# A change to a kernel

A Trainium2 kernel in raw Bass. Each change is traced through the code before it is run; then its result is given, and at the end why.

## The kernel

This version passes the check below. Parts that the changes do not touch are left out, as marked.

~~~python
from contextlib import ExitStack
import numpy as np
import concourse.bass as bass
from concourse import mybir
F32 = mybir.dt.float32
BF16 = mybir.dt.bfloat16
F16 = mybir.dt.float16
ALU = mybir.AluOpType
ACT = mybir.ActivationFunctionType
AX = mybir.AxisListType
P = 128
B = 2
SEQ = 512
TOK = B * SEQ
D = 256
DC = D // P
NT = TOK // P
TPB = SEQ // P
HD = 16
NH = 16
GH = 4
NG = NH // GH
# ... lines 23 to 25 left out
E = 8
# ... lines 27 to 29 left out
NBLK = (2 * TOK + E * (P - 1)) // P
QUAD = 4
NQUAD = (NBLK + QUAD - 1) // QUAD
NF = 1024
LN_EPS = 1e-5
# ... lines 35 to 41 left out
def build(nc, W, out):
    ctx = ExitStack()
    with ctx:
# ... lines 45 to 48 left out
        X = sb("X", [P, NT, D])
        XN = sb("XN", [P, NT, D])
        XNT = sb("XNT", [P, DC, TOK])
        R1 = sb("R1", [P, 16384])
        W1 = sb("W1", [P, 4864])
# ... lines 54 to 69 left out
        stat = sb("stat", [P, NT, 6])
        mv = sb("mv", [P, NT, 2])
        rstd = sb("rstd", [P, NT])
        mhalf = sb("mhalf", [P, 2 * NT])
# ... lines 74 to 87 left out
        S = R2[:, 4096:6144].rearrange("p (m d) -> p m d", m=NT)
# ... lines 89 to 125 left out
        wqkv23 = W1[:, 4096:4864].rearrange("p (s c n) -> p s c n", s=3, c=DC)
# ... lines 127 to 194 left out
        var_ready, rstd_ready, xn_ready = sem("var_ready"), sem("rstd_ready"), sem("xn_ready")
        xnt_ps, xnt_ready = sem("xnt_ps"), sem("xnt_ready")
# ... lines 197 to 208 left out
        coreb = [{k: sem(f"{k}_{l}") for k in
# ... lines 210 to 212 left out
        wq_in, wk_in, wv_in = sem("wq_in"), sem("wk_in"), sem("wv_in")
        rope_mul, qk_ready, v_ready = sem("rope_mul"), sem("qk_ready"), sem("v_ready")
        ot_ps, ot_sb, out_ps, s_ready = sem("ot_ps"), sem("ot_sb"), sem("out_ps"), sem("s_ready")
        zeroed, rank_ps, slots_ready, owner_ready, scattered = (
            sem(n) for n in ("zeroed", "rank_ps", "slots_ready", "owner_ready", "scattered"))
        xblk_ps, xblk_sb, gu_blk, s_blk, h_blk, hT_ps, hT_sb, y_blk, y_blk_sb = (
            sem(n) for n in ("xblk_ps", "xblk_sb", "gu_blk", "s_blk", "h_blk", "hT_ps", "hT_sb", "y_blk", "y_blk_sb"))
        xblk_in, y_out, picked_in = ([sem(f"{n}_{i}") for i in range(2)] for n in ("xblk_in", "y_out", "picked_in"))
        xb_ready, parts_ready = sem("xb_ready"), sem("parts_ready")
        FFN_SEMS = (("gu_ps", "act", "prod", "h", "y_ps", "f", "g", "mul", "xup"),
                    ("gu_ps", "act", "h", "y_ps", "f", "g", "xup"),
                    ("gu_ps", "act", "y_ps", "f", "g", "mul", "xup"),
                    ("gu_ps", "act", "prod", "part2", "h", "y_ps", "f", "g", "mul"))
        ffn = [{k: sem(f"{k}_{l}") for k in FFN_SEMS[l]} for l in range(4)]
# ... lines 227 to 232 left out
        LN_PAIRS = NT // 2
# ... lines 234 to 236 left out
        KV3_STEPS = {1: ("q", 0), 3: ("k", 0), 4: ("v", 0), 5: ("q", 1), 6: ("k", 1), 7: ("v", 1)}
        TILES = B * TPB
# ... lines 239 to 245 stand in the diff
        PJ2.append(("q", 0, 1, 7))
        for unit in range(NH * B):
            g, w = unit // (GROUP * B), unit % (GROUP * B)
            if w in KV2_UNITS and g + 1 < KV2:
                EVENT2[unit * TPB + 1] = len(PJ2)
                PJ2.append(KV2_UNITS[w] + (g + 1, 7))
            if unit + 3 < NH * B:
                EVENT2[unit * TPB + 3] = len(PJ2)
                PJ2.append(("q", (unit + 3) % B, (unit + 3) // B, 7))
        def nth_qk(e):
            return sum(1 for x in PJ2[:e] if x[0] != "v")
        def nth_v(e):
            return sum(1 for x in PJ2[:e] if x[0] == "v")
        def nth(kind, e):
            return sum(1 for x in PJ2[:e] if x[0] == kind)
        def event_of(kind, b, i):
            return [(x[0], x[1], x[2]) for x in PJ2].index((kind, b, i))
# ... lines 263 to 265 left out
        def _(sp):
            for m in range(NT):
                sp.dma_start(X[:, m, :], W["x"][m]).then_inc(ld["x"], 16)
            n_const = 0
            for t, s in ((identf, "identf"), (identb, "identb"), (mask_qk, "mask_qk"), (mask_kq, "mask_kq"),
# ... lines 271 to 273 left out
                sp.dma_start(dst, W[s]).then_inc(ld["identf" if s == "identf" else "const"], 16)
                n_const += 1
                if s == "identf":
                    sp.dma_start(wqkv0, W["wqkv0"]).then_inc(ld["attn0"], 16)
                    sp.dma_start(wo0, W["wo0"]).then_inc(ld["attn0"], 16)
            assert n_const == N_CONST
            for t, s in ((sg0, "sg0"), (su0, "su0"), (sd0, "sd0")):
                sp.dma_start(t, W[s]).then_inc(ld["ffn0"], 16)
# ... lines 282 to 287 left out
            with sp.Fori(0, NG - 1) as g:
                maxima_rows(g, 1)
                maxima_rows(g + 1, 0)
            maxima_rows(NG - 1, 1)
            sp.wait_ge(out_ps, NT)
            sp.dma_start(wqkv1, W["wqkv1"]).then_inc(ld["attn1"], 16)
            sp.dma_start(wo1, W["wo1"]).then_inc(ld["attn1"], 16)
            sp.dma_start(W1[:, 768:896].bitcast(BF16), W["route_b"]).then_inc(ld["attn1"], 16)
            sp.dma_start(W1[:, 896:1024 + NBLK * E], W["route_f"]).then_inc(ld["attn1"], 16)
            sp.wait_ge(ffn[0]["y_ps"], NT)
            sp.wait_ge(zeroed, 32)
            for t, s in ((egu1, "egu1"), (wda1, "wda1"), (wdb1, "wdb1"), (sgu1, "sgu1"), (sd1, "sd1")):
                sp.dma_start(t, W[s]).then_inc(ld["ffn1"], 16)
            def quad(i):
                return QUAD * i, min(QUAD * i + QUAD, NBLK)
            def block_rows(t, i):
                n0, n1 = quad(i)
                return t[n0 * P:n1 * P, :].rearrange("(n p) d -> p n d", p=P)
            def load_rows(i):
# ... lines 307 to 328 stand in the diff
            sp.dma_start(mask_row, W["mask_row"]).then_inc(ld["ffn2"], 16)
            sp.dma_start(wa, W["wa2"]).then_inc(ld["ffn2"], 16)
            sp.dma_start(wb, W["wb2"]).then_inc(ld["ffn2"], 16)
            sp.dma_start(bout, W["bout2"]).then_inc(ld["ffn2"], 16)
            pj_ps = corea[0]["pj_ps"]
            for e, (kind, b, i, bank) in enumerate(PJ2):
                if b == 0:
                    continue
                if kind == "q" and i + 1 < NH:
                    sp.wait_ge(pj_ps, e + 1)
                    sp.dma_start(wqkv23[:, 0], wq[i + 1]).then_inc(wq_in, 16)
                elif kind == "k" and i + 1 < KV2:
                    sp.wait_ge(pj_ps, e + 1)
                    sp.dma_start(wqkv23[:, 1], wk[i + 1]).then_inc(wk_in, 16)
                elif kind == "v" and i + 1 < KV2:
                    sp.wait_ge(pj_ps, e + 1)
                    sp.dma_start(wqkv23[:, 2], wv[i + 1]).then_inc(wv_in, 16)
            ca = corea[1]
            wq, wk, wv = W["wq3"], W["wk3"], W["wv3"]
            sp.wait_ge(out_ps, NT * 3)
            sp.dma_start(wqkv23[:, 0], wq[0]).then_inc(ca["wqk"], 16)
            sp.dma_start(wqkv23[:, 1], wk[0]).then_inc(ca["wqk"], 16)
            sp.dma_start(wqkv23[:, 2], wv[0]).then_inc(ca["wv"], 16)
            sp.dma_start(wo23, W["wo3"]).then_inc(ld["wo3"], 16)
            sp.wait_ge(ffn[2]["y_ps"], NT)
            sp.wait_ge(ffn[2]["f"], NT + 2)
            sp.dma_start(wa, W["wa3"]).then_inc(ld["ffn3"], 16)
            sp.dma_start(wb, W["wb3"]).then_inc(ld["ffn3"], 16)
            sp.dma_start(bout, W["bout3"]).then_inc(ld["ffn3"], 16)
            with sp.Fori(0, NH - 1) as i:
                sp.wait_ge(ca["pj_ps"], i * 6 + 5)
                sp.dma_start(wqkv23[:, 0], wq[i + 1]).then_inc(ca["wqk"], 16)
                sp.dma_start(wqkv23[:, 1], wk[i + 1]).then_inc(ca["wqk"], 16)
                sp.wait_ge(ca["pj_ps"], i * 6 + 6)
                sp.dma_start(wqkv23[:, 2], wv[i + 1]).then_inc(ca["wv"], 16)
            for m in range(NT):
                sp.wait_ge(fin, m // 2 + 1)
                sp.dma_start(out[m], X[:, m, :]).then_inc(ld["stored"], 16)
            sp.wait_ge(ld["stored"], 16 * NT)
        @block.gpsimd
        def _(pool):
            steps = [0]
            def own(ins):
                steps[0] += 1
                ins.then_inc(pool_step, 1)
                pool.wait_ge(pool_step, steps[0])
# ... lines 375 to 383 stand in the diff
                res = RES[:, 0:(nq + nk) * HD].rearrange("p (h e) -> p h e", e=HD)
                k = res[:, nq:nq + nk].unsqueeze(2).broadcast_to([P, nk, 2, HD])
# ... lines 386 to 394 left out
            def stage_v(l):
                cb = coreb[l]
                pool.wait_ge(v_stored, NT * (l + 1))
                for g in range(NG):
                    for b in range(B):
                        pool.wait_ge(cb["otok_done"], g * B + b + 1)
                        if l == 0:
                            src = R2[:, 0:4096].rearrange("p (m g r) -> p m g r", m=NT, g=NG)
# ... lines 403 to 417 left out
            def gather():
                for i in range(2):
                    pool.wait_ge(y_out[i], 16 * (NQUAD // 2))
# ... lines 421 to 427 left out
            for t, s in ((eg0, "eg0"), (eu0, "eu0"), (ed0, "ed0")):
                pool.dma_start(t, W[s]).then_inc(ld["ffn0cast"], 16)
# ... lines 430 to 432 left out
            pool.dma_start(by_part[:, 12:NBLK], zeros[:, 0:NBLK - 12]).then_inc(zeroed, 16)
# ... lines 434 to 440 left out
            pool.wait_ge(coreb[0]["st_ps"], NG * B * GH * TPB)
# ... lines 442 to 444 left out
            pool.wait_ge(out_ps, NT)
            pool.memset(R2[:, 0:1024], 1.0).then_inc(const_made, 1)
            def rms(b):
# ... lines 448 to 454 left out
                pool.tensor_tensor(qk, qk, half, ALU.pow).then_inc(rms_rstd, 1)
# ... lines 456 to 475 left out
            pool.partition_all_reduce(small[:, 44:48], small[:, 40:44], P,
                                      bass.bass_isa.ReduceOp.add).then_inc(tern_all, 1)
            pool.wait_ge(q_max, 1)
            pool.partition_all_reduce(small[:, 57:58], small[:, 56:57], P,
                                      bass.bass_isa.ReduceOp.max).then_inc(q_all, 1)
# ... lines 481 to 490 stand in the diff
                            ins = tr(PS[k][:, (m * DC + c) * P:(m * DC + c + 1) * P],
                                     XN[:, 2 * k + m, c * P:(c + 1) * P], identf[:, :])
                    ins.then_inc(xnt_ps, 1)
            def router(l, rw, n):
                if l == 0:
                    pe.wait_ge(ld["const"], 16 * (N_CONST - 1))
                pe.wait_ge(xnt_ready, LN_PAIRS * (l + 1))
# ... lines 498 to 521 left out
            def project01(l):
# ... lines 523 to 542 left out
                else:
                    pe.wait_ge(xnt_ready, 2 * LN_PAIRS)
# ... lines 545 to 680 left out
            def out_projection(l, heads, w, n):
# ... lines 682 to 684 left out
                for m in range(NT):
                    if l == 0 and m == 2:
                        pe.wait_ge(comb_sb, 1)
                    if m >= 4:
                        pe.wait_ge(s_ready, NT * l + m - 3)
# ... lines 690 to 692 left out
                    ins.then_inc(out_ps, 1)
                pe.wait_ge(s_ready, NT * l + 6)
# ... lines 695 to 719 left out
            def attention2():
                ca = corea[0]
                def free(e):
                    kind = PJ2[e][0]
                    if kind == "v":
                        pe.wait_ge(v_ready, nth_v(e) + 1)
                    else:
                        pe.wait_ge(rope_mul, nth_qk(e) + 1)
                def project(e):
                    kind, b, i, bank = PJ2[e]
                    same = [x for x in range(e) if PJ2[x][3] == bank]
                    if same:
                        free(same[-1])
                    if kind == "v":
                        pe.wait_ge(wv_in, 16 * (i + 1))
                        ins = v_tiles(PS[bank], b)
                    elif kind == "q":
                        pe.wait_ge(wq_in, 16 * (i + 1))
                        ins = qk_tile(PS[bank], 0, b)
                    else:
                        pe.wait_ge(wk_in, 16 * (i + 1))
                        ins = qk_tile(PS[bank], 1, b)
                    ins.then_inc(ca["pj_ps"], 1)
# ... lines 743 to 749 left out
                def turn(u):
                    pe.wait_ge(ca["p_ready"], u + 1)
# ... lines 752 to 758 stand in the diff
                    b, g = unit % B, unit // B // GROUP
                    pe.wait_ge(ca["pt_sb"], u + 1)
                    pe.wait_ge(v_ready, nth_v(event_of("v", b, g)) + 1)
# ... lines 762 to 774 stand in the diff
                        scores(u + 4)
                    if u in EVENT2:
                        project(EVENT2[u])
                    if u % TPB == TPB - 1:
                        values(u)
            def attention3():
                ca = corea[1]
                nt, npj = TILES, 6
                def project(kind, b, n, wn, ahead=0):
                    bank = PS[6 + n % 2] if ahead else PS[7]
                    pe.wait_ge(ca["wv" if kind == "v" else "wqk"], wn)
                    if ahead == 0 or n >= 1:
                        pe.wait_ge(ca["pj_used"], n + 1 - ahead)
                    ins = v_tiles(bank, b) if kind == "v" else qk_tile(bank, 0 if kind == "q" else 1, b)
                    ins.then_inc(ca["pj_ps"], 1)
                def scores(n0, u, npjd):
                    b = u // TPB % B
                    pe.wait_ge(ca["pj_used"], npjd + 1)
                    pe.wait_ge(ca["e_ready"], n0 + u + 1)
                    score_tile(u, qs[b], ks[b]).then_inc(ca["s_ps"], 1)
                def turn(n0, u):
                    pe.wait_ge(ca["p_ready"], n0 + u + 1)
                    pe.wait_ge(ca["pt_sb"], n0 + u + 1)
                    turn_tile(u).then_inc(ca["pt_ps"], 1)
                def values(n0, u, unit):
                    b = u // TPB % B
                    pe.wait_ge(ca["pt_sb"], n0 + u + 1 + 2)
# ... lines 802 to 824 left out
                pe.wait_ge(xnt_ready, LN_PAIRS * 4)
# ... lines 826 to 871 left out
                            ins = mm(PS[6 + t % 2][:, 0:D], a, w, start=n == 0, stop=n == nm - 1)
                        ins.then_inc(f["y_ps"], 1)
# ... lines 874 to 879 stand in the diff
                    if n >= 2:
                        pe.wait_ge(xblk_sb, n - 1)
                    for c in range(DC):
                        ins = tr(PS[n % 2][:, c * P:(c + 1) * P], xblk[:, n % (2 * QUAD), c * P:(c + 1) * P], identf[:, :])
                    ins.then_inc(xblk_ps, 1)
                def gate_up(n):
                    pe.wait_ge(xblk_sb, n + 1)
                    if n >= 2:
                        pe.wait_ge(h_blk, n - 1)
# ... lines 889 to 893 left out
                def turn_hidden(n):
                    pe.wait_ge(h_blk, n + 1)
                    if n >= 2:
                        pe.wait_ge(hT_sb, n - 1)
                    for j in range(2):
                        ins = tr(PS[4 + n % 2][0:HC, j * P:(j + 1) * P], hblk[n % 2][:, j * HC:(j + 1) * HC], identf[:, :])
                    ins.then_inc(hT_ps, 1)
                def down(n):
# ... lines 902 to 909 stand in the diff
                    ins.then_inc(y_blk, 1)
                owner = {}
                for i in range(NBLK + 3):
                    if i < NBLK:
                        turn_rows(i)
                    if i >= 3:
                        turn_hidden(i - 3)
# ... lines 917 to 929 stand in the diff
                        i = k % 2
                        if k >= 2:
                            pe.wait_ge(f["h"], k - 1)
                        for s in range(2):
                            for c in range(DC):
# ... lines 935 to 943 stand in the diff
                        ins = mm(PS[6 + m % 2][:, 0:D], h1[0:r, n, m * P:(m + 1) * P], sd1[0:r, n, :],
                                 start=n == 0, stop=n == nm - 1)
                    ins.then_inc(f["y_ps"], 1)
            def ffn23(l):
                f = ffn[l]
# ... lines 949 to 951 left out
                with pe.Fori(0, B) as b:
# ... lines 953 to 962 left out
                    for t in range(TPB):
                        pe.wait_ge(f["f"], b * TPB + t + 1)
                        for m in range(8):
# ... lines 966 to 969 left out
                            for s in range(3):
# ... lines 971 to 973 left out
                                    a, w = h3p[:, s, m, t * P:(t + 1) * P], tb[:, m, :]
# ... lines 975 to 992 stand in the diff
                    out_projection(l, OT23, wo23, NH)
                    ffn23(l)
        @block.scalar
        def _(act):
# ... lines 997 to 1004 stand in the diff
                    copy(dst, src).then_inc(xnt_ready, 1)
# ... lines 1006 to 1072 left out
            def attention01(l):
                cb = coreb[l]
                causal = l == 0
                act.sem_inc(cb["pb_ready"], 4)
                def copy_maxima(g, b):
                    act.wait_ge(nm_ps, g * B + b + 1 + 2)
                    act.wait_ge(nm_row[b], 64 * (g + B))
                    copy(MT[b], PS[TURN_BANK][:, :].bitcast(BF16)[0:3 * GH, 0:SEQ]).then_inc(nm_sb, 1)
                def body(g, last):
                    for w in range(B * TPB):
# ... lines 1083 to 1088 left out
                        for h in range(GH):
                            act.wait_ge(cb["st_ps"], (g * (B * TPB) + w) * GH + h + 1)
                            fn(PT[:, w % 2, h, q0:SEQ], PS[SCORE_BANK[h]][:, q0:SEQ], ACT.Exp,
                               scale=HD ** -0.5).then_inc(cb["pb_ready"], 1)
# ... lines 1093 to 1098 left out
            def turn_copy(l):
                for k in range(LN_PAIRS):
                    act.wait_ge(ot_ps, LN_PAIRS * l + k + 1)
# ... lines 1102 to 1104 left out
            def out_copy(l):
                for m in range(NT):
                    act.wait_ge(out_ps, NT * l + m + 1)
                    copy(S[:, m, :], PS[4 + m % 4][:, 0:D]).then_inc(s_ready, 1)
# ... lines 1109 to 1115 left out
            def attention2():
# ... lines 1117 to 1128 left out
                def store_v(e):
                    kind, b, i, bank = PJ2[e]
                    if kind == "v":
                        act.wait_ge(ca["pj_ps"], e + 1)
                        copy(vv2[i % 2][b].rearrange("p j e -> p (j e)"), PS[bank][:, :]).then_inc(v_ready, 1)
                def store_output(unit):
# ... lines 1135 to 1144 stand in the diff
                    if u % TPB == 0 and u > 0:
                        store_output(u // TPB - 1)
                    if u - 1 in EVENT2:
                        store_v(EVENT2[u - 1])
                    store_pt(u)
                store_output(NH * B - 1)
            def attention3():
# ... lines 1152 to 1157 left out
                def exponent(n0, u):
                    act.wait_ge(ca["nm"], n0 + u + 1)
                    act.wait_ge(ca["pt_ps"], n0 + u + 1)
                    exp_tile(u).then_inc(ca["e_ready"], 1)
                def store_pt(n0, u, unit):
                    act.wait_ge(ca["pt_ps"], n0 + u + 1 + 4)
# ... lines 1164 to 1202 left out
            def ffn0():
                f = ffn[0]
                nm_ = 13
                with act.Fori(0, B) as b:
# ... lines 1207 to 1210 left out
                    for t in range(TPB):
                        act.wait_ge(f["f"], b * TPB + t + 1 + 2)
                        act.wait_ge(f["xup"], b * TPB + t + 1)
                        fn(gpost[t % 2], fpost[t % 2], ACT.Silu).then_inc(f["g"], 1)
            def experts1():
                def store_hidden(n):
                    act.wait_ge(hT_ps, n + 1)
                    if n >= 2:
                        act.wait_ge(y_blk, n - 1)
                    copy(hblkT[n % 2], PS[4 + n % 2][0:HC, 0:2 * P]).then_inc(hT_sb, 1)
                def silu(n):
                    act.wait_ge(gu_blk, n + 1)
                    if n >= 2:
                        act.wait_ge(h_blk, n - 1)
                    fn(sblk[n % 2], PS[2 + n % 2][:, 0:IE], ACT.Silu).then_inc(s_blk, 1)
                for i in range(NBLK + 3):
                    if i >= 3:
                        store_hidden(i - 3)
                    if 1 <= i <= NBLK:
                        silu(i - 1)
            def shared1():
                f = ffn[1]
# ... lines 1233 to 1239 left out
                for m in range(NT):
                    act.wait_ge(f["f"], m + 1)
# ... lines 1242 to 1247 stand in the diff
                with act.Fori(0, B) as b:
                    for m in range(8):
# ... lines 1250 to 1258 left out
                    if l == 2:
                        for t in range(TPB):
                            act.wait_ge(f["f"], b * TPB + t + 1 + 2)
                            act.wait_ge(f["xup"], b * TPB + t + 1)
                            fn(gpost[t % 2], fpost16[t % 2], ACT.Silu).then_inc(f["g"], 1)
                if l == 3:
                    for k in range(NT // 2):
                        act.wait_ge(f["f"], 2 + NT + k + 1)
# ... lines 1267 to 1273 stand in the diff
                    project01(l)
# ... lines 1275 to 1280 stand in the diff
                    out_copy(l)
# ... lines 1282 to 1288 stand in the diff
                    out_copy(l)
                    ffn23(l)
        @block.vector
        def _(dve):
            tt, ts, stt, cp = dve.tensor_tensor, dve.tensor_scalar, dve.scalar_tensor_tensor, dve.tensor_copy
            steps = [0]
            def own(ins):
# ... lines 1296 to 1315 stand in the diff
                dve.wait_ge(logit_ps, l + 1)
                if l == 0:
                    dve.wait_ge(ld["const"], 16 * (N_CONST - 1))
                logits = PS[7][:, 0:128].rearrange("p (m e) -> p m e", e=16)[:, :, 0:E]
                own(dve.tensor_reduce(rs[:, 0, :], logits, AX.X, ALU.max))
                tt(rt[:, 0], logits, over_e(rs[:, 0, :]), ALU.subtract).then_inc(logit_sub, 1)
            def probabilities(l):
                dve.wait_ge(logit_exp, 1 if l == 0 else 3)
                own(dve.tensor_reduce(rs[:, 1, :], rt[:, 1], AX.X, ALU.add))
                own(dve.reciprocal(rs[:, 2, :], rs[:, 1, :]))
                own(tt(rt[:, 2], rt[:, 1], over_e(rs[:, 2, :]), ALU.mult))
            def largest(k):
                left = rt[:, 2] if k == 0 else rt[:, 6]
                dsc = desc[:, :].unsqueeze(1).broadcast_to([P, NT, E])
                own(dve.tensor_reduce(rs[:, 3, :], left, AX.X, ALU.max))
                own(tt(rt[:, 3], left, over_e(rs[:, 3, :]), ALU.is_equal))
                own(tt(rt[:, 3], rt[:, 3], dsc, ALU.mult))
                own(dve.tensor_reduce(rs[:, 4, :], rt[:, 3], AX.X, ALU.max))
# ... lines 1334 to 1340 left out
            def chosen():
                tt(comb[:, :, :], rt[:, 4], rt[:, 5], ALU.add).then_inc(comb_ready, 1)
# ... lines 1343 to 1349 left out
            def slots():
# ... lines 1351 to 1372 left out
                cp(owner_i[0:1, :], W1[0:1, 1472:1472 + NBLK]).then_inc(owner_ready, 1)
            def stack_split(l, m, src, nq, nk):
# ... lines 1375 to 1381 left out
                tt(res, src.rearrange("p (h e) -> p h e", e=HD), stk[:, 0:n, 0, :], ALU.subtract).then_inc(res1, 1)
# ... lines 1383 to 1435 left out
            def attention01(l):
# ... lines 1437 to 1439 left out
                dve.sem_inc(cb["otok_done"], 2)
                def normalise(g, b):
# ... lines 1442 to 1444 left out
                    tt(O_tok[:, b * TPB:(b + 1) * TPB, bass.ds(g * (GH * HD), GH * HD)]
                       .rearrange("p t (h e) -> p t h e", e=HD),
                       tk[:, :, :, 0:HD], den[:, :, :].unsqueeze(3).broadcast_to([P, TPB, GH, HD]),
                       ALU.mult).then_inc(cb["otok_done"], 1)
# ... lines 1449 to 1491 left out
            def attention2():
# ... lines 1493 to 1497 left out
                def inverse(u):
# ... lines 1499 to 1502 left out
                    ts(p, p, erec[:, c:c + 1], None, ALU.mult).then_inc(ca["p_ready"], 1)
                def rotate2(e):
                    kind, b, i, bank = PJ2[e]
                    if kind == "v":
                        return
                    n, x, hf = nth_qk(e), PS[bank], DH // 2
                    t, u = rope_t[n % 2], rope_u[n % 2]
                    dve.wait_ge(ca["pj_ps"], e + 1)
                    tt(t, x[:, :], rope2[:, 0, :], ALU.mult)
                    tt(u[0:hf, :], x[hf:, :], rope2[hf:, 1, :], ALU.mult)
# ... lines 1513 to 1520 stand in the diff
                inverse(1)
                for u in range(STEPS2):
# ... lines 1523 to 1526 left out
                    if u in EVENT2:
                        rotate2(EVENT2[u])
            def attention3():
                ca = corea[1]
                nt, npj = TILES, 6
                def maximum(n0, u):
                    dve.wait_ge(ca["s_ps"], n0 + u + 1)
                    max_tile(u).then_inc(ca["nm"], 1)
                def normalise(n0, u):
                    dve.wait_ge(ca["e_ready"], n0 + u + 1 + 4)
# ... lines 1537 to 1539 left out
                    ts(p, p, erec[:, c:c + 1], None, ALU.mult).then_inc(ca["p_ready"], 1)
# ... lines 1541 to 1565 left out
            def ffn0():
# ... lines 1567 to 1570 left out
                dve.sem_inc(f["xup"], 2)
                dve.sem_inc(f["f"], 2)
                with dve.Fori(0, B) as b:
# ... lines 1574 to 1585 left out
                    def update(t):
# ... lines 1587 to 1590 left out
                        tt(X[:, tile, :], X[:, tile, :], gpost[t % 2], ALU.add).then_inc(f["xup"], 1)
                    for t in range(TPB):
                        dve.wait_ge(f["y_ps"], b * TPB + t + 1)
                        tt(fpost[t % 2], PS[6 + t % 2][:, 0:D], XN[:, b * TPB + t, :], ALU.add).then_inc(f["f"], 1)
# ... lines 1595 to 1597 left out
                dve.wait_ge(f["xup"], NT + 2)
            def experts1():
                def store_rows(n):
                    dve.wait_ge(xblk_ps, n + 1)
                    if n >= 2:
                        dve.wait_ge(gu_blk, n - 1)
                    cp(xblkT[n % 2], PS[n % 2][:, 0:2 * P]).then_inc(xblk_sb, 1)
                def hidden(n):
                    dve.wait_ge(s_blk, n + 1)
                    if n >= 2:
                        dve.wait_ge(hT_ps, n - 1)
                    tt(hblk[n % 2], sblk[n % 2], PS[2 + n % 2][:, IE:I2], ALU.mult).then_inc(h_blk, 1)
                def store_y(n):
                    dve.wait_ge(y_blk, n + 1)
                    q = n // QUAD
                    if q >= 2:
                        dve.wait_ge(y_out[q % 2], 16 * (q // 2))
                    cp(yblk[:, n % (2 * QUAD), :], PS[6 + n % 2][:, 0:D]).then_inc(y_blk_sb, 1)
                for i in range(NBLK + 3):
                    if i < NBLK:
                        store_rows(i)
                    if 1 <= i <= NBLK:
                        hidden(i - 1)
                    if i >= 3:
                        store_y(i - 3)
            def shared1():
                f = ffn[1]
                nm = len(SH1)
                def weigh(m):
                    dve.wait_ge(picked_in[m // TPB], 16 * 2 * TPB)
                    own(ts(picked[:, 1, m, :], picked[:, 1, m, :], rs[:, 5, m:m + 1], None, ALU.mult))
                    own(stt(out=picked[:, 0, m, :], in0=picked[:, 0, m, :], scalar=rs[:, 4, m:m + 1], in1=picked[:, 1, m, :],
                            op0=ALU.mult, op1=ALU.add))
                def update(m):
                    dve.wait_ge(f["g"], m + 1)
                    own(tt(gpost[m % 2], gpost[m % 2], S[:, m, :], ALU.mult))
                    tt(X[:, m, :], X[:, m, :], gpost[m % 2], ALU.add).then_inc(f["xup"], 1)
                for k in range(B * nm):
                    n, b = k % nm, k // nm
                    r = SH1[n][1]
# ... lines 1638 to 1645 stand in the diff
                    stt(out=fpost[m % 2], in0=PS[6 + m % 2][:, 0:D], scalar=sgate[:, m:m + 1], in1=picked[:, 0, m, :],
# ... lines 1647 to 1654 stand in the diff
                dve.wait_ge(ca["o_ps"], NH * B + (2 if l == 3 else 0))
                if l == 2:
                    for src, p in ((wa, wap.rearrange("p s c n -> p s (c n)")),
                                   (wb, wbp.rearrange("p s m n -> p s (m n)"))):
                        own(cp(p[:, 0], src))
                        own(tt(wres, src, p[:, 0], ALU.subtract))
                        own(cp(p[:, 1], wres))
                        own(tt(p[:, 2], wres, p[:, 1], ALU.subtract))
                    dve.sem_inc(parts_ready, 1)
                else:
# ... lines 1665 to 1668 left out
                    own(tt(xres, x, p[:, 0], ALU.subtract))
                    own(cp(p[:, 1], xres))
                    own(tt(p[:, 2], xres, p[:, 1], ALU.subtract))
# ... lines 1672 to 1674 left out
                if l == 2:
                    dve.sem_inc(f["xup"], 2)
                with dve.Fori(0, B) as b:
                    if l == 3:
                        def third(m):
                            dve.wait_ge(f["part2"], b * 8 + m + 1)
                            tt(h3p[:, 2, m, :], h3f[m % 4], h3p[:, 1, m, :], ALU.subtract).then_inc(f["h"], 1)
                        for m in range(8):
                            dve.wait_ge(f["act"], b * 8 + m + 1 + 2)
                            tt(h3f[m % 4], h3f[m % 4], h3p[:, 0, m, :], ALU.subtract).then_inc(f["prod"], 1)
# ... lines 1685 to 1689 left out
                    def update(t):
# ... lines 1691 to 1694 left out
                        tt(X[:, tile, :], X[:, tile, :], gpost[t % 2], ALU.add).then_inc(f["xup"], 1)
                    for t in range(TPB):
                        dve.wait_ge(f["y_ps"], b * TPB + t + 1)
                        y = PS[6 + t % 2][:, 0:D]
                        if l == 2:
                            tt(fpost16[t % 2], y, bout, ALU.add).then_inc(f["f"], 1)
                            if t >= 1:
                                update(t - 1)
                        else:
                            tile = b * TPB + t
                            stt(y3[:, tile, :], y, small[:, 49:50], bout, ALU.mult, ALU.add).then_inc(f["f"], 1)
# ... lines 1706 to 1710 left out
                if l == 2:
                    dve.wait_ge(f["xup"], NT + 2)
# ... lines 1713 to 1733 left out
            def finish():
                f = ffn[3]
                def gate(k, m):
                    dve.wait_ge(f["g"], k + 1)
                    own(tt(y3[:, m, :], y3[:, m, :], S[:, m, :], ALU.mult))
                    tt(X[:, m, :], X[:, m, :], y3[:, m, :], ALU.add).then_inc(fin, 1)
                dve.wait_ge(f["mul"], NT)
                dve.tensor_reduce(small[:, 56:57], rstd[:, :], AX.X, ALU.max).then_inc(q_max, 1)
                dve.wait_ge(q_all, 1)
                own(ts(small[:, 58:59], small[:, 57:58], 1.0 / QMAX, 1e-8, ALU.mult, ALU.add))
                own(dve.reciprocal(small[:, 59:60], small[:, 58:59]))
                pairs = [slice(2 * k, 2 * k + 2) for k in range(NT // 2)]
                for k, m in enumerate(pairs):
                    y = y3[:, m, :]
                    own(ts(y, y, small[:, 59:60], ROUND, ALU.mult, ALU.add))
                    own(ts(y, y, ROUND, QMAX, ALU.subtract, ALU.min))
                    ts(y, y, -QMAX, small[:, 58:59], ALU.max, ALU.mult).then_inc(f["f"], 1)
                    if k >= 1:
# ... lines 1752 to 1758 stand in the diff
                    project01(l)
                    if l == 1:
# ... lines 1761 to 1764 left out
                    else:
                        experts1()
# ... lines 1767 to 1786 left out
    before = (np.arange(P)[:, None] < np.arange(P)[None]).astype(np.float32)
# ... lines 1788 to 1853 left out
~~~

## The check

Each version is built for the chip and then run in the instruction-level simulator with its race detector on. The run must end, and the outputs must be finite and agree with the reference within bounds. A version can fail by a data race, a semaphore race, a deadlock, NaN or inf, wrong values, a read of memory that it has not written, or a refusal by the build. The simulator fills memory that was never written with NaN and refuses most reads of bytes that still belong to an earlier tile.

## Change 1, to the kernel above

~~~diff
--- before.py
+++ after.py
@@ -239,7 +239,7 @@
         PLAN3 = KV3_STEPS
         GROUP = NH // KV2
         STEPS2 = NH * TILES
-        PJ2 = [("q", 0, 0, 6), ("k", 0, 0, 7), ("q", 1, 0, 4), ("k", 1, 0, 5), ("v", 0, 0, 6), ("v", 1, 0, 7)]
+        PJ2 = [("q", 0, 0, 4), ("k", 0, 0, 5), ("v", 0, 0, 6), ("q", 1, 0, 7), ("k", 1, 0, 4), ("v", 1, 0, 5)]
         N_FIRST = len(PJ2)
         KV2_UNITS = {1: ("k", 0), 3: ("k", 1), 5: ("v", 0), 6: ("v", 1)}
         EVENT2 = {1: N_FIRST}
@@ -307,22 +307,22 @@
                 n0, n1 = quad(i)
                 r = QUAD * (i % 2)
                 sp.dma_start(xblk[:, r:r + n1 - n0, :], block_rows(xg, i)).then_inc(xblk_in[i % 2], 16)
+            sp.dma_start(wqkv23[:, 0], W["wq2"][0]).then_inc(wq_in, 16)
+            sp.dma_start(wqkv23[:, 1], W["wk2"][0]).then_inc(wk_in, 16)
+            sp.dma_start(wqkv23[:, 2], W["wv2"][0]).then_inc(wv_in, 16)
             sp.wait_ge(scattered, 16 * 2 * NT)
             load_rows(0)
             load_rows(1)
-            sp.wait_ge(out_ps, NT * 2)
-            sp.dma_start(wqkv23[:, 0], W["wq2"][0]).then_inc(wq_in, 16)
-            sp.dma_start(wqkv23[:, 1], W["wk2"][0]).then_inc(wk_in, 16)
-            sp.dma_start(wqkv23[:, 2], W["wv2"][0]).then_inc(wv_in, 16)
             for i in range(NQUAD):
                 n0, n1 = quad(i)
                 r = QUAD * (i % 2)
-                if 1 <= i < NQUAD - 1:
-                    sp.wait_ge(xblk_ps, n0)
-                    load_rows(i + 1)
+                if i + 2 < NQUAD:
+                    sp.wait_ge(xblk_ps, n1)
+                    load_rows(i + 2)
                 sp.wait_ge(y_blk_sb, n1)
                 sp.dma_start(block_rows(yg, i), yblk[:, r:r + n1 - n0, :]).then_inc(y_out[i % 2], 16)
             wq, wk, wv = W["wq2"], W["wk2"], W["wv2"]
+            sp.wait_ge(out_ps, NT * 2)
             sp.dma_start(wo23, W["wo2"]).then_inc(ld["wo2"], 16)
             sp.wait_ge(ffn[1]["y_ps"], NT)
             sp.dma_start(rope2, W["rope2"]).then_inc(ld["ffn2"], 16)
@@ -375,9 +375,11 @@
             pool.memset(mhalf[:, :], -0.5).then_inc(const_made, 1)
             pool.wait_ge(const_made, 1)
             def ln_rstd(l):
-                pool.wait_ge(var_ready, l + 1)
-                own(pool.tensor_scalar(rstd[:, :], mv[:, :, 1], LN_EPS, None, ALU.add))
-                pool.tensor_tensor(rstd[:, :], rstd[:, :], mhalf[:, 0:NT], ALU.pow).then_inc(rstd_ready, 1)
+                for b in range(B):
+                    r = rstd[:, TPB * b:TPB * (b + 1)]
+                    pool.wait_ge(var_ready, B * l + b + 1)
+                    own(pool.tensor_scalar(r, mv[:, TPB * b:TPB * (b + 1), 1], LN_EPS, None, ALU.add))
+                    pool.tensor_tensor(r, r, mhalf[:, 0:TPB], ALU.pow).then_inc(rstd_ready, 1)
             def stack_part2(l, m, nq, nk):
                 pool.wait_ge(res1, NT * l + m + 1)
                 stk = STK[m % 2]
@@ -481,10 +483,10 @@
         @block.tensor
         def _(pe):
             mm, tr = pe.matmul, pe.transpose
-            def ln_transpose(l):
+            def ln_transpose(l, pairs=range(LN_PAIRS)):
                 if l == 0:
                     pe.wait_ge(ld["identf"], 16)
-                for k in range(LN_PAIRS):
+                for k in pairs:
                     pe.wait_ge(xn_ready, NT * l + 2 * k + 2)
                     for m in range(2):
                         for c in range(DC):
@@ -752,7 +754,7 @@
                     if u >= 2:
                         pe.wait_ge(ca["pt_sb"], u - 1)
                     else:
-                        free(2 + u)
+                        free(4 + u)
                     turn_tile(u).then_inc(ca["pt_ps"], 1)
                 def values(u):
                     unit = u // TPB
@@ -762,13 +764,20 @@
                     if unit >= 1:
                         pe.wait_ge(ca["o_used"], unit)
                     else:
-                        free(4)
+                        free(2)
                     value_tiles(unit % 2, vv2[g % 2][b]).then_inc(ca["o_ps"], 1)
+                pe.wait_ge(xnt_ready, LN_PAIRS * 2 + 2)
+                project(0)
+                project(1)
+                pe.wait_ge(ffn[1]["f"], NT)
+                project(2)
+                ln_transpose(2, (2, 3))
                 pe.wait_ge(xnt_ready, LN_PAIRS * 3)
-                for e in range(N_FIRST):
-                    project(e)
+                project(3)
+                project(4)
                 for u in range(4):
                     scores(u)
+                project(5)
                 for u in range(STEPS2):
                     turn(u)
                     if u + 4 < STEPS2:
@@ -874,6 +883,7 @@
             def experts1():
                 pe.wait_ge(ld["ffn1"], 80)
                 pe.wait_ge(owner_ready, 1)
+                pe.wait_ge(coreb[1]["pb_ready"], (NG * B * TPB + 1) * GH)
                 def turn_rows(n):
                     q = n // QUAD
                     pe.wait_ge(xblk_in[q % 2], 16 * (q // 2 + 1))
@@ -902,8 +912,6 @@
                     pe.wait_ge(hT_sb, n + 1)
                     if n >= 2:
                         pe.wait_ge(y_blk_sb, n - 1)
-                    else:
-                        pe.wait_ge(s_ready, NT * 2)
                     for j, w in enumerate((wda1, wdb1)):
                         ins = mm(PS[6 + n % 2][:, 0:D], hblkT[n % 2][:, j * P:(j + 1) * P],
                                  w[:, bass.ds(owner[n], 1), :].rearrange("p a n -> p (a n)"), start=j == 0, stop=j == 1)
@@ -917,13 +925,17 @@
                     if 1 <= i <= NBLK:
                         owner[i - 1] = pe.value_load(owner_i[0:1, i - 1:i], min_val=0, max_val=E - 1)
                         gate_up(i - 1)
+                    if i == 3:
+                        pe.wait_ge(coreb[1]["otok_done"], NG * B + 2)
                     if i >= 3:
                         down(i - 3)
+                pe.wait_ge(xblk_sb, NBLK)
+                pe.wait_ge(h_blk, NBLK)
+                pe.wait_ge(hT_sb, NBLK)
+                pe.wait_ge(y_blk_sb, NBLK)
             def shared1():
                 f = ffn[1]
                 nm = len(SH1)
-                pe.wait_ge(xblk_sb, NBLK)
-                pe.wait_ge(h_blk, NBLK)
                 for b in range(B):
                     for n, (c0, r) in enumerate(SH1):
                         k = b * nm + n
@@ -935,9 +947,11 @@
                                 ins = mm(PS[2 * s + i][0:r, :], sgu1[:, s, c, c0:c0 + r], XNT[:, c, b * SEQ:(b + 1) * SEQ],
                                          start=c == 0, stop=c == DC - 1)
                         ins.then_inc(f["gu_ps"], 1)
-                pe.wait_ge(y_blk_sb, NBLK)
+                pe.wait_ge(s_ready, NT * 2)
                 pe.wait_ge(f["h"], B * nm)
                 for m in range(NT):
+                    if m == NT - 2:
+                        ln_transpose(2, (0, 1))
                     if m >= 2:
                         pe.wait_ge(f["f"], m - 1)
                     for n, (c0, r) in enumerate(SH1):
@@ -975,18 +989,20 @@
                                 ins = mm(PS[6 + t % 2][:, 0:D], a, w, start=m == 0 and s == 0, stop=m == 7 and s == 2)
                         ins.then_inc(f["y_ps"], 1)
             for l in range(4):
-                ln_transpose(l)
+                if l != 2:
+                    ln_transpose(l)
                 if l < 2:
                     if l == 0:
                         router(0, rw0, E)
                     project01(l)
                     attention01(l)
+                    if l == 1:
+                        experts1()
                     turn_heads(l)
                     out_projection(l, OT01, (wo0, wo1)[l], DC)
                     if l == 0:
                         ffn0()
                     else:
-                        experts1()
                         shared1()
                 else:
                     (attention2, attention3)[l - 2]()
@@ -997,8 +1013,8 @@
             fn = nc.scalar.activation
             def copy(dst, src):
                 return nc.scalar.copy(dst, src)
-            def ln_copy(l):
-                for k in range(LN_PAIRS):
+            def ln_copy(l, pairs=range(LN_PAIRS)):
+                for k in pairs:
                     act.wait_ge(xnt_ps, LN_PAIRS * l + k + 1)
                     src = PS[k][:, :].rearrange("p (m c t) -> p c m t", m=2, c=DC)
                     dst = XNT[:, :, 2 * k * P:(2 * k + 2) * P].rearrange("p c (m t) -> p c m t", m=2)
@@ -1135,10 +1151,11 @@
                     head, b = unit // B, unit % B
                     act.wait_ge(ca["o_ps"], unit + 1)
                     copy(OT23[:, head, b * SEQ:(b + 1) * SEQ], PS[6][:, :]).then_inc(ca["o_used"], 1)
-                for e in range(N_FIRST):
-                    store_v(e)
+                store_v(2)
+                ln_copy(2, (2, 3))
                 for u in range(3):
                     exponent(u)
+                store_v(5)
                 for u in range(STEPS2):
                     if u + 3 < STEPS2:
                         exponent(u + 3)
@@ -1242,6 +1259,8 @@
                     if m >= 2:
                         act.wait_ge(f["xup"], m - 1)
                     fn(gpost[m % 2], fpost[m % 2], ACT.Silu).then_inc(f["g"], 1)
+                    if m == TPB:
+                        ln_copy(2, (0, 1))
             def ffn23(l):
                 f = ffn[l]
                 act.sem_inc(f["act"], 2)
@@ -1267,7 +1286,8 @@
                         y = y3[:, 2 * k:2 * k + 2, :]
                         fn(y, y, ACT.Silu).then_inc(f["g"], 1)
             for l in range(4):
-                ln_copy(l)
+                if l != 2:
+                    ln_copy(l)
                 if l < 2:
                     if l == 0:
                         router_act(0)
@@ -1275,6 +1295,8 @@
                     if l == 1:
                         router_act(1)
                     attention01(l)
+                    if l == 1:
+                        experts1()
                     turn_copy(l)
                     if l == 0:
                         comb_copy(0, E)
@@ -1282,7 +1304,6 @@
                     if l == 0:
                         ffn0()
                     else:
-                        experts1()
                         shared1()
                 else:
                     (attention2, attention3)[l - 2]()
@@ -1296,20 +1317,26 @@
                 steps[0] += 1
                 ins.then_inc(dve_step, 1)
                 dve.wait_ge(dve_step, steps[0])
+            def ln_stats(l, b):
+                for m in range(TPB * b, TPB * (b + 1)):
+                    ins = dve.bn_stats(stat[:, m, :], X[:, m, :])
+                own(ins)
+                for m in range(TPB * b, TPB * (b + 1)):
+                    ins = dve.bn_aggr(mv[:, m, :], stat[:, m, :])
+                ins.then_inc(var_ready, 1)
+            def ln_scale(l, b):
+                dve.wait_ge(var_ready, B * l + b + 1)
+                dve.wait_ge(rstd_ready, B * l + b + 1)
+                for m in range(TPB * b, TPB * (b + 1)):
+                    ts(XN[:, m, :], X[:, m, :], mv[:, m, 0:1], rstd[:, m:m + 1], ALU.subtract, ALU.mult)\
+                        .then_inc(xn_ready, 1)
             def layer_norm(l):
                 if l == 0:
                     dve.wait_ge(ld["x"], 16 * NT)
-                for m in range(NT):
-                    ins = dve.bn_stats(stat[:, m, :], X[:, m, :])
-                own(ins)
-                for m in range(NT):
-                    ins = dve.bn_aggr(mv[:, m, :], stat[:, m, :])
-                ins.then_inc(var_ready, 1)
-                dve.wait_ge(var_ready, l + 1)
-                dve.wait_ge(rstd_ready, l + 1)
-                for m in range(NT):
-                    ts(XN[:, m, :], X[:, m, :], mv[:, m, 0:1], rstd[:, m:m + 1], ALU.subtract, ALU.mult)\
-                        .then_inc(xn_ready, 1)
+                for b in range(B):
+                    ln_stats(l, b)
+                for b in range(B):
+                    ln_scale(l, b)
             def over_e(x):
                 return x.unsqueeze(2).broadcast_to([P, NT, E])
             def router(l):
@@ -1513,8 +1540,11 @@
                     tt(u[hf:, :], x[0:hf, :], rope2[0:hf, 1, :], ALU.mult).then_inc(rope_mul, 1)
                     dve.wait_ge(rope_mul, n + 1)
                     tt(qs[b] if kind == "q" else ks2[i % 2][b], t, u, ALU.add).then_inc(qk_ready, 1)
-                for e in range(N_FIRST):
-                    rotate2(e)
+                rotate2(0)
+                ln_scale(2, 1)
+                rotate2(1)
+                rotate2(3)
+                rotate2(4)
                 for u in range(4):
                     maximum(u)
                 inverse(0)
@@ -1638,8 +1668,10 @@
                     dve.wait_ge(f["act"], k + 1)
                     tt(h1[0:r, n, b * SEQ:(b + 1) * SEQ], act01[k % 2][0:r, :], PS[2 + k % 2][0:r, :], ALU.mult)\
                         .then_inc(f["h"], 1)
-                for m in range(NT):
-                    weigh(m)
+                    if 1 <= k <= LN_PAIRS:
+                        weigh(2 * k - 2)
+                        weigh(2 * k - 1)
+                def tail(m):
                     dve.wait_ge(f["y_ps"], m + 1)
                     if m >= 2:
                         dve.wait_ge(f["g"], m - 1)
@@ -1647,8 +1679,17 @@
                         op0=ALU.mult, op1=ALU.add).then_inc(f["f"], 1)
                     if m >= 1:
                         update(m - 1)
+                for m in range(TPB + 1):
+                    tail(m)
+                dve.wait_ge(f["xup"], TPB)
+                ln_stats(2, 0)
+                tail(TPB + 1)
+                ln_scale(2, 0)
+                for m in range(TPB + 2, NT):
+                    tail(m)
                 update(NT - 1)
                 dve.wait_ge(f["xup"], NT)
+                ln_stats(2, 1)
             def ffn23(l):
                 f = ffn[l]
                 ca = corea[l - 2]
@@ -1752,7 +1793,8 @@
                         gate(k - 1, pairs[k - 1])
                 gate(NT // 2 - 1, pairs[-1])
             for l in range(4):
-                layer_norm(l)
+                if l != 2:
+                    layer_norm(l)
                 if l < 2:
                     if l == 0:
                         router(0)
~~~

### Trace

1. Hunks in order.
- PJ2: new order and banks: q0/4, k0/5, v0/6, q1/7, k1/4, v1/5.
- sp: `wqkv23` loads move above the `scattered` wait; `load_rows(i + 2)` on `xblk_ps >= n1`; the `out_ps` wait moves below the quad loop.
- Pool `ln_rstd`: two halves; `var_ready` and `rstd_ready` count 2 per layer.
- PE `ln_transpose` takes pairs; `turn` uses `free(4 + u)`, `values` uses `free(2)`; new attention2 prologue; `experts1` moves before `turn_heads` with new waits; `shared1` transposes pairs 0 and 1 at m = 6.
- Act: `ln_copy` takes pairs, is called in `shared1` after m = 4 and in attention2; `experts1` moves before `turn_copy`.
- DVE: `ln_stats`/`ln_scale` halves, woven into `shared1` and attention2; `weigh` moves into the hidden loop.

2. Bank reuse in PJ2. Event 4 (k1, bank 4) finds same = [0], and `free(0)` waits rope_mul >= 1. Event 5 (v1, bank 5) finds [1]: rope_mul >= 2. Event 6 (q of head 1, bank 7) finds [3]: nth_qk(3) + 1 = 3, the rotation of q1. `turn(0)` waits `free(4)`, rope_mul >= 4; `turn(1)` waits `free(5)`, v_ready >= 2. `values(0)` waits `free(2)`, v_ready >= 1, for bank 6, which `store_output` reads as `PS[6]`. If `turn_tile` uses banks 4 and 5, as the old pairing with events 2 and 3 (banks 4, 5) indicates, each indicator names the last projection in its bank.

3. Weight reload in sp. The loop skips b == 0 and waits `pj_ps >= e + 1` for q1 (4), k1 (5) and v1 (6). Each is the second reader of its third of `wqkv23`, and PE completes in program order, so the overwrite comes after both reads. Rotations now run 0, 1, 3, 4, so qk counts are 0 to 3 as before; v counts 0 and 1 match `store_v(2)` and `store_v(5)`.

4. Is the early `wqkv23` load safe? It writes W1 columns 4096 to 4863. The printed layer 1 uses of W1 are 768:896, 896:1024 + 23*8 = 1208, and 1472:1495, all below. Where `wqkv1` and `wo1` lie is left out. Layer 0 readers are behind `ffn[0]["y_ps"] >= NT`. No printed line overlaps.

5. xblk ring, NBLK = 3064 // 128 = 23, NQUAD = 6. i = 0: wait xblk_ps 4, load quad 2 into slot 0, whose four blocks are transposed. i = 3: wait 16, load quad 5 into slot 1 after quad 3. i = 4 and 5 load nothing. PE reaches xblk_ps 4 at its trip 3 without needing y of quad 0 stored; quad 1 is already resident. xblk_in[0] reaches 32 only by a load issued after PE met 16, so two loads never share a count in flight.

6. Do the moved experts collide with attention banks? `act.sem_inc(cb["pb_ready"], 4)` plus 32 * 4 exps gives 132, and the wait is (32 + 1) * 4 = 132: every score read is over. Maxima copies precede those exps on act's strict FIFO. The attention outputs are read by DVE `normalise`; otok_done reaches 2 + 8 = 10, the awaited value, before `down(0)` writes bank 6. `turn_hidden(0)` writes bank 4 just before that wait. Whether this is safe turns on the output banks; the lines naming them are left out. `down(1)` comes after the wait.

7. After the experts, PE waits xblk_sb, h_blk, hT_sb and y_blk_sb at 23, so all eight banks have been read before `turn_heads`. Act and PE use the same new order, experts then heads; DVE goes from attention to experts and has no part in the head copies. S is written later but still read only in `update`, and `pe.wait_ge(s_ready, NT * 2)` precedes the shared downs into banks 6 and 7. `O_tok` must now survive the experts and perhaps the gather into `picked`; whether they share bytes is in omitted allocation lines. `xblk` rows 0 and 1 were already loaded before out_ps in the old order, so that one at least was live beside the heads.

8. `weigh` calls run for k = 1 to 4, covering m = 0 to 7 only if B * nm >= 5, that is nm >= 3. The length of SH1 is left out; nothing printed shows it as 2. Their wait on `picked_in` needs y_out complete, which needs only y_blk_sb 23, already produced by DVE's own experts. No cycle appears there.

9. Can `shared1` deadlock at its woven points? DVE does tail 0 to 4; tail 4 ends in update(3), xup = 4. `ln_stats(2, 0)` raises var_ready from 4 to 5; Pool awaits 5. tail(5) needs y_ps 6, issued by PE at m = 5 after f >= 4; update(4) needs g >= 5, which act gives at m = 4 before it enters `ln_copy`. Then `ln_scale(2, 0)` raises xn_ready to 20. PE at m = 6 waits 18 and 20, transposes, xnt_ps 9 and 10; act copies and goes on with m = 5 (f 6, xup 4). tail(6) then gets y_ps 7, g >= 5. The chain closes, provided Pool has reached `ln_rstd(2)`; its call place is omitted, but `gather` ended before `weigh` passed.

10. Data hazards there. Banks 0 and 1 were last read for the shared gates, and `f["h"] >= B * nm` precedes the transposes. XNT columns 0 to 511 are overwritten only after those transposes, hence after all gate matmuls on PE. XN of layer 1, if the scatter reads it, is behind `scattered`, then xblk_in, xblk_ps and DVE's wait. X tile 3 is covered by `dve.wait_ge(f["xup"], TPB)`, tiles 4 to 7 by xup 8. The Trainium skill's PSUM page says engines must be kept apart per bank and quadrant; act reads 0 and 1 while PE writes 6 and 7.

11. Split norm elsewhere. Layer 0: var_ready 1, 2; layer 1: 3, 4; layer 2: 5, 6; layer 3: 7, 8. Pool and DVE both use B * l + b + 1. The halves of `mv` and `rstd` are disjoint, `own` waits between Pool's add and pow, and `mhalf[:, 0:TPB]` matches four columns. xn_ready goes 20 to 24, meeting 22 and 24 for pairs 2 and 3.

12. attention2 prologue. PE: xnt_ready 10 holds after pairs 0 and 1; projects 0 and 1 use banks 4 and 5, freed by s_ready 16. `ffn[1]["f"] >= NT` frees 6 and 7. Project 2 and transposes 2, 3 follow. DVE: `rotate2(0)` needs pj_ps 1, then `ln_scale(2, 1)`; act: `store_v(2)` needs pj_ps 3, then the copies. xnt_ready 12 releases projects 3 and 4 and the scores, which therefore follow act's reads of banks 2 and 3. Project 5 needs only rope_mul 2; `store_v(5)` follows three exponents, which need scores 0 to 2 and their maxima. None depends on event 5, so the order is acyclic. vv2 is first written after f = 8, past shared readers of h1 and picked.

13. Counts, banks and waits on the printed lines agree. The riskiest access is `turn_rows` and the later expert writes into attention's banks; the wait for 132 closes the score banks and the wait for 10 closes bank 6. What remains open is buffer sharing in omitted allocations (`O_tok` against expert buffers, W1's top) and SH1's length. The forecast is that the version passes, with a data race or wrong values from such sharing as the leading alternative.

Verdict before the run: it passes the check (chance of passing: 77 in 100).

### Result

The version passed the check. It also gave the right result on a Trainium2 chip.

## Why change 1 passed

A near version failed with a data race:

~~~text
RaceCondition: Single-core race (core 0)
READ(W1) without proper synchronization with prior op WRITE(W1) that updates loaded_wo2 to 16, but this READ only waited on loaded_wo2 >= 0. The prior op is SDMA packets on HWDGE queue of SP (qSPDynamicHW) engines 0,1,2,3,4,5,6,7,8,9,10,11,12,13,14,15 (#80 on engine 0).
Prior Instruction I-231 :  SP DMACopy out=[dt.float32@W1_set:[[4864, 128], [1, 4096]]] in=[dt.float32@in_wo2_set:[[4096, 128], [1, 4096]]] queue=qSPDynamicHW mode=Copy oob_is_err=True cce_op=AluOpType.bypass single_packet=False ant_dge_precooked=True  update:S[loaded_wo2]+=16
[cut]
~~~

From that version to this one:

~~~diff
--- before.py
+++ after.py
@@ -323,4 +323,5 @@
                 sp.dma_start(block_rows(yg, i), yblk[:, r:r + n1 - n0, :]).then_inc(y_out[i % 2], 16)
             wq, wk, wv = W["wq2"], W["wk2"], W["wv2"]
+            sp.wait_ge(out_ps, NT * 2)
             sp.dma_start(wo23, W["wo2"]).then_inc(ld["wo2"], 16)
             sp.wait_ge(ffn[1]["y_ps"], NT)
~~~

The place that could break most easily is the load of `wo23`. The change runs `experts1()` before `turn_heads(l)` and `out_projection`. The last `sp.wait_ge(y_blk_sb, n1)`, with n1 = 23, can therefore be met while the layer 1 output projection is still to come. Finishing the quad loop no longer says that `wo1` has been read.

This version keeps `sp.wait_ge(out_ps, NT * 2)` and puts it directly before `sp.dma_start(wo23, W["wo2"])`. The sixteenth `out_ps` increment rides on the last layer 1 projection, so every earlier `wo1` read is over before the DMA writes W1.

The near version lacks only that line. Its message names I-231, a DMA from `in_wo2` over 4096 columns of W1, and a later READ(W1) that waited only for `loaded_wo2 >= 0`. The reader is cut from the message; it is likely a layer 1 matmul reading `wo1`. The views of `wo1` and `wo23` are not printed. The rule comes from the message and the code: an overwrite by DMA must be ordered after the last reader of the old bytes. The `wqkv23` loads write columns 4096 to 4863, which no printed layer 1 line reads, and the run shows no race on them above the wait.

The trace in hindsight. The forecast was right, but the trace named another place as the riskiest. Step 1 recorded that the `out_ps` wait moves below the quad loop, and no later step asked what it now guards. Step 4 checked only the `wqkv23` columns, and step 13 named the expert writes. The recounted 132, 10, 23, 18, 20 and the `pj_ps` values 4, 5, 6 all stand.

Step 2 rested on a guess at the banks of `turn_tile`. Steps 6, 7, 8 and 9 leaned on left-out lines: the attention output banks, the sharing of `O_tok`, the length of SH1 and the place of `ln_rstd(2)`. The simulator pass shows no race or deadlock from these in the checker, and the chip run gave the right result.

To carry over. When a block of compute is moved ahead of another on one engine, recheck each DMA that overwrites weights behind a wait on the moved block. Name the wait that still covers the last reader of the old weights.
